# Splitting the router and FFN up-projection weights into high and low float32r parts on GpSimd instead of ScalarE and VectorE

A Trainium2 kernel in raw Bass, reviewed for correctness before it was run.

## The reference

~~~python
import numpy as np
import jax
import jax.numpy as jnp
def _softmax(x, axis=-1):
    return jax.nn.softmax(x, axis=axis)
def _gelu(x):
    return jax.nn.gelu(x, approximate=True)
def _silu(x):
    return jax.nn.silu(x)
def _sigmoid(x):
    return jax.nn.sigmoid(x)
def _layernorm(x, axis=-1, eps=1e-05):
    m = jnp.mean(x, axis=axis, keepdims=True)
    v = jnp.var(x, axis=axis, keepdims=True)
    return (x - m) / jnp.sqrt(v + eps)
def _scatter_add(tgt, idx, src, axis=0):
    return tgt.at[idx].add(src)
def _segment_sum(src, seg, n):
    return jax.ops.segment_sum(src, seg, n)
kernel_name = 'mk_seq_postln_d2_jaxref_r8_3eb1c5'
def setup_inputs(seed: int=0):
    np.random.seed(seed)
    _w = jnp.asarray
    def _L0_attn_setup():
        import jax, jax.numpy as jnp
        import numpy as np
        EPS = 1e-06
        def _rmsnorm(x, scale):
            var = jnp.mean(jnp.square(x), axis=-1, keepdims=True)
            return x * jax.lax.rsqrt(var + EPS) * scale
        key = jax.random.key(seed)
        ks = jax.random.split(key, 6)
        B, S, D, H, Dh = (2, 256, 128, 16, 64)
        x = jax.random.normal(ks[0], (B, S, D), dtype=jnp.float32)
        norm_scale = jnp.ones((D,), dtype=jnp.float32)
        wq = jax.random.normal(ks[1], (D, H, Dh), dtype=jnp.float32) / np.sqrt(D)
        wk = jax.random.normal(ks[2], (D, H, Dh), dtype=jnp.float32) / np.sqrt(D)
        wv = jax.random.normal(ks[3], (D, H, Dh), dtype=jnp.float32) / np.sqrt(D)
        w_out = jax.random.normal(ks[4], (H, Dh, D), dtype=jnp.float32) / np.sqrt(H * Dh)
        b_out = jnp.zeros((D,), dtype=jnp.float32)
        return {'x': x, 'norm_scale': norm_scale, 'wq': wq, 'wk': wk, 'wv': wv, 'w_out': w_out, 'b_out': b_out}
    _L0_attn_in = _L0_attn_setup()
    def _L0_ffn_setup():
        import jax, jax.numpy as jnp
        import numpy as np
        D = 128
        H = 256
        E = 8
        TOP_K = 2
        N_SHARED = 1
        B, S = (2, 128)
        key = jax.random.key(seed)
        ks = jax.random.split(key, 12)
        sc = 0.02
        return {'hidden': jax.random.normal(ks[0], (B, S, D), jnp.float32), 'router_w': jax.random.normal(ks[1], (D, E), jnp.float32) * sc, 'router_b': jnp.zeros((E,), jnp.float32), 'sw1': jax.random.normal(ks[2], (D, H), jnp.float32) * sc, 'sb1': jnp.zeros((H,), jnp.float32), 'sw2': jax.random.normal(ks[3], (H, D), jnp.float32) * sc, 'sb2': jnp.zeros((D,), jnp.float32), 'rw1': jax.random.normal(ks[4], (E, D, H), jnp.float32) * sc, 'rb1': jnp.zeros((E, H), jnp.float32), 'rw2': jax.random.normal(ks[5], (E, H, D), jnp.float32) * sc, 'rb2': jnp.zeros((E, D), jnp.float32)}
    _L0_ffn_in = _L0_ffn_setup()
    def _L1_attn_setup():
        import jax, jax.numpy as jnp
        import numpy as np
        N_HEADS = 16
        SCALE = 8.0
        key = jax.random.key(seed)
        k1, k2, k3, k4 = jax.random.split(key, 4)
        b, n, d_model, inner = (8, 256, 128, 128)
        x = jax.random.normal(k1, (b, n, d_model), dtype=jnp.float32)
        Wqkv = jax.random.normal(k2, (3 * inner, d_model), dtype=jnp.float32) * (1.0 / np.sqrt(d_model))
        Wproj = jax.random.normal(k3, (d_model, inner), dtype=jnp.float32) * (1.0 / np.sqrt(inner))
        bproj = jax.random.normal(k4, (d_model,), dtype=jnp.float32) * 0.01
        return {'x': x, 'Wqkv': Wqkv, 'Wproj': Wproj, 'bproj': bproj}
    _L1_attn_in = _L1_attn_setup()
    def _L1_ffn_setup():
        import jax, jax.numpy as jnp
        import numpy as np
        B, S, D, E, K = (4, 256, 128, 8, 2)
        H = 4 * D
        key = jax.random.key(seed)
        k0, k1, k2, k3 = jax.random.split(key, 4)
        x = jax.random.normal(k0, (B, S, D), dtype=jnp.float32)
        router_w = jax.random.normal(k1, (E, D), dtype=jnp.float32) * 0.02
        w1 = jax.random.normal(k2, (E, H, D), dtype=jnp.float32) * 0.02
        w2 = jax.random.normal(k3, (E, D, H), dtype=jnp.float32) * 0.02
        return {'x': x, 'router_w': router_w, 'w1': w1, 'w2': w2}
    _L1_ffn_in = _L1_ffn_setup()
    _d = {'L0_attn_x': _L0_attn_in['x'], 'L0_attn_norm_scale': _L0_attn_in['norm_scale'], 'L0_attn_wq': _L0_attn_in['wq'], 'L0_attn_wk': _L0_attn_in['wk'], 'L0_attn_wv': _L0_attn_in['wv'], 'L0_attn_w_out': _L0_attn_in['w_out'], 'L0_attn_b_out': _L0_attn_in['b_out'], 'L0_ffn_router_w': _L0_ffn_in['router_w'], 'L0_ffn_router_b': _L0_ffn_in['router_b'], 'L0_ffn_sw1': _L0_ffn_in['sw1'], 'L0_ffn_sb1': _L0_ffn_in['sb1'], 'L0_ffn_sw2': _L0_ffn_in['sw2'], 'L0_ffn_sb2': _L0_ffn_in['sb2'], 'L0_ffn_rw1': _L0_ffn_in['rw1'], 'L0_ffn_rb1': _L0_ffn_in['rb1'], 'L0_ffn_rw2': _L0_ffn_in['rw2'], 'L0_ffn_rb2': _L0_ffn_in['rb2'], 'L1_attn_Wqkv': _L1_attn_in['Wqkv'], 'L1_attn_Wproj': _L1_attn_in['Wproj'], 'L1_attn_bproj': _L1_attn_in['bproj'], 'L1_ffn_router_w': _L1_ffn_in['router_w'], 'L1_ffn_w1': _L1_ffn_in['w1'], 'L1_ffn_w2': _L1_ffn_in['w2']}
    _x0 = _d['L0_attn_x']
    _d['L0_attn_x'] = jax.random.normal(jax.random.fold_in(jax.random.key(seed), 1), (16, 256, 128), dtype=_x0.dtype)
    del _x0
    return _d
def reference(L0_attn_x, L0_attn_norm_scale, L0_attn_wq, L0_attn_wk, L0_attn_wv, L0_attn_w_out, L0_attn_b_out, L0_ffn_router_w, L0_ffn_router_b, L0_ffn_sw1, L0_ffn_sb1, L0_ffn_sw2, L0_ffn_sb2, L0_ffn_rw1, L0_ffn_rb1, L0_ffn_rw2, L0_ffn_rb2, L1_attn_Wqkv, L1_attn_Wproj, L1_attn_bproj, L1_ffn_router_w, L1_ffn_w1, L1_ffn_w2):
    def _L0_attn_ref(x, norm_scale, wq, wk, wv, w_out, b_out):
        import jax, jax.numpy as jnp
        import numpy as np
        EPS = 1e-06
        def _rmsnorm(x, scale):
            var = jnp.mean(jnp.square(x), axis=-1, keepdims=True)
            return x * jax.lax.rsqrt(var + EPS) * scale
        dtype = x.dtype
        softmax_dtype = jnp.float32
        h = _rmsnorm(x, norm_scale)
        q = jnp.einsum('bsd,dhe->bshe', h, wq)
        k = jnp.einsum('bsd,dhe->bshe', h, wk)
        v = jnp.einsum('bsd,dhe->bshe', h, wv)
        head_dim = q.shape[-1]
        scale = head_dim ** (-0.5)
        q = (q * scale).astype(softmax_dtype)
        kf = k.astype(softmax_dtype)
        weights = jnp.einsum('bqhd,bkhd->bhqk', q, kf)
        weights = jax.nn.softmax(weights, axis=-1).astype(dtype)
        new_vals = jnp.einsum('bhqk,bkhd->bqhd', weights, v).astype(dtype)
        out = jnp.einsum('bqhe,hed->bqd', new_vals, w_out) + b_out
        return out
    def _L0_ffn_ref(hidden, router_w, router_b, sw1, sb1, sw2, sb2, rw1, rb1, rw2, rb2):
        import jax, jax.numpy as jnp
        import numpy as np
        D = 128
        H = 256
        E = 8
        TOP_K = 2
        N_SHARED = 1
        B, S = (2, 128)
        b, s, d = hidden.shape
        T = b * s
        flat = hidden.reshape(T, d)
        router_logits = flat @ router_w + router_b
        router_probs = jax.nn.softmax(router_logits, axis=-1)
        topk_probs, topk_idx = jax.lax.top_k(router_probs, TOP_K)
        weights = jnp.zeros_like(router_probs).at[jnp.arange(T)[:, None], topk_idx].add(topk_probs)
        sh = jax.nn.gelu(flat @ sw1 + sb1, approximate=False)
        shared_out = (sh @ sw2 + sb2) / N_SHARED
        h1 = jax.nn.gelu(jnp.einsum('td,edh->teh', flat, rw1) + rb1[None], approximate=False)
        expert_out = jnp.einsum('teh,ehd->ted', h1, rw2) + rb2[None]
        mixed = jnp.einsum('ted,te->td', expert_out, weights)
        return (shared_out + mixed).reshape(b, s, d)
    def _L1_attn_ref(x, Wqkv, Wproj, bproj):
        import jax, jax.numpy as jnp
        import numpy as np
        N_HEADS = 16
        SCALE = 8.0
        b, n, _ = x.shape
        qkv = jnp.einsum('bnm,fm->bnf', x, Wqkv)
        qkv = qkv.reshape(b, n, N_HEADS, -1)
        dh = qkv.shape[3] // 3
        q, k, v = (qkv[..., :dh], qkv[..., dh:2 * dh], qkv[..., 2 * dh:])
        scores = jnp.einsum('bnhd,bngd->bnhg', q, k) / SCALE
        attn = jax.nn.softmax(scores, axis=-1)
        out = jnp.einsum('bnhg,bngd->bnhd', attn, v)
        out = out.reshape(b, n, -1)
        return jnp.einsum('bni,mi->bnm', out, Wproj) + bproj
    def _L1_ffn_ref(x, router_w, w1, w2):
        import jax, jax.numpy as jnp
        import numpy as np
        B, S, D, E, K = (4, 256, 128, 8, 2)
        H = 4 * D
        b, s, d = x.shape
        e = router_w.shape[0]
        logits = jnp.einsum('bsd,ed->bse', x, router_w)
        probs = jax.nn.softmax(logits, axis=-1)
        topk_vals, topk_idx = jax.lax.top_k(probs, K)
        x_flat = x.reshape(b * s, d)
        vals = topk_vals.reshape(b * s, K)
        idx = topk_idx.reshape(b * s, K)
        out = jnp.zeros_like(x_flat)
        for eid in range(e):
            w = jnp.sum(jnp.where(idx == eid, vals, jnp.zeros((), x.dtype)), axis=-1)
            h = jax.nn.gelu(x_flat @ w1[eid].T, approximate=False)
            y = h @ w2[eid].T
            out = out + w[:, None] * y
        return out.reshape(b, s, d)
    x = L0_attn_x
    x = _layernorm(x + _L0_attn_ref(x, L0_attn_norm_scale, L0_attn_wq, L0_attn_wk, L0_attn_wv, L0_attn_w_out, L0_attn_b_out), axis=-1)
    x = _layernorm(x + _L0_ffn_ref(x, L0_ffn_router_w, L0_ffn_router_b, L0_ffn_sw1, L0_ffn_sb1, L0_ffn_sw2, L0_ffn_sb2, L0_ffn_rw1, L0_ffn_rb1, L0_ffn_rw2, L0_ffn_rb2), axis=-1)
    x = _layernorm(x + _L1_attn_ref(x, L1_attn_Wqkv, L1_attn_Wproj, L1_attn_bproj), axis=-1)
    x = _layernorm(x + _L1_ffn_ref(x, L1_ffn_router_w, L1_ffn_w1, L1_ffn_w2), axis=-1)
    return x
_drawn_inputs = setup_inputs
def setup_inputs(seed=0):
    import zlib
    import numpy as np
    out = dict(_drawn_inputs(seed))
    spreads = {'L0_attn_norm_scale': (1.0, 0.2),
     'L0_attn_b_out': (0.0, 0.1),
     'L0_ffn_router_b': (0.0, 0.631),
     'L0_ffn_sb1': (0.0, 0.51),
     'L0_ffn_sb2': (0.0, 0.1),
     'L0_ffn_rb1': (0.0, 0.8),
     'L0_ffn_rb2': (0.0, 0.34)}
    factors = {'L0_ffn_rw1': 6.506,
     'L0_ffn_rw2': 5.839,
     'L1_attn_bproj': 5.695,
     'L1_ffn_router_w': 5.284,
     'L1_ffn_w1': 4.695,
     'L1_ffn_w2': 4.652}
    for name, (base, spread) in spreads.items():
        noise = np.random.default_rng([zlib.crc32(name.encode()), seed]).standard_normal(out[name].shape)
        drawn = base * np.exp(spread * noise) if base else spread * noise
        out[name] = jnp.asarray(drawn.astype(out[name].dtype))
    for name, factor in factors.items():
        out[name] = (out[name] * factor).astype(out[name].dtype)
    return out
~~~

## The kernel before

This version passed the check below.

Parts that the change does not touch are left out, as marked.

~~~python
import concourse.bass as bass
from concourse import mybir
from contextlib import ExitStack
F32 = mybir.dt.float32
F32R = mybir.dt.float32r
ALU = mybir.AluOpType
ACT = mybir.ActivationFunctionType
AX = mybir.AxisListType
P = 128
ROWS, S, D = 16, 256, 128
NT = S // P
H, DH = 16, 64
HP = H // 2
E = 8
HID0, HID1 = 256, 512
M0, M1 = HID0 // P, HID1 // P
NH1, DH1 = 16, 8
SCALE = float(DH) ** -0.5
LN_EPS, RMS_EPS = 1e-5, 1e-6
SPLIT1 = 4
FIRST, LAST = 2, ROWS - 2
FILL_B = {(0, 1): ["D0p2"], (1, 0): ["WT0"], (1, 1): ["D0p3"], (2, 0): ["D0base"], (3, 0): ["X2T"], (3, 1): ["LQ0", "LQ1"]}
FILL_C = {(2, 1): ["D1e0"], (4, 1): ["D1e1"], (5, 1): ["D1e2"], (6, 1): ["D1e3"], (7, 0): ["D1e4"], (7, 1): ["D1e5"]}
def fill_units(it, s, place):
    b, c = 1 <= it <= ROWS, 2 <= it <= ROWS + 1
    return (FILL_B.get((s, place), []) if b else []) + (FILL_C.get((s, place), []) if c else [])
def pe_units(it):
    a, b, c, nxt = it < ROWS, 1 <= it <= ROWS, 2 <= it <= ROWS + 1, it < ROWS - 1
# ... lines 29 to 31 left out
    def put(ring, *names, on=True):
        for name in names if on else ():
            banks = rings.get(ring, [ring])
            order.append((name, banks[turn.get(ring, 0) % len(banks)]))
# ... lines 36 to 40 left out
    for s in range(HP):
        put("S0", f"S{2 * s + 2}", on=a and s + 1 < HP)
        put("S1", f"S{2 * s + 3}", on=a and s + 1 < HP)
        put("A", f"O{s - 1}", on=a and s >= 1)
        put("F", *fill_units(it, s, 0))
        put("T0", f"T{2 * s}", on=a)
        put("T1", f"T{2 * s + 1}", on=a)
        put("A", f"QK{s + 3}", on=a and s + 3 < HP)
        put("A", "HT", on=nxt and s == HP - 2)
        put("F", *fill_units(it, s, 1))
    put("A", f"O{HP - 1}", "OUT", on=a)
# ... lines 52 to 72 left out
PRE = [("HT", "A0"), ("V0", "A1"), ("V1", "A0"), ("V2", "A1"), ("V3", "A0"), ("QK0", "A1"), ("QK1", "A0"), ("S0", "S0"), ("S1", "S1")]
BANKS = ["S0", "S1", "T0", "T1", "A0", "A1", "F0", "F1"]
# ... lines 75 to 86 left out
class Iteration:
# ... lines 88 to 100 left out
    def fill(self, name, before=0):
        bank, n = self.nth[name]
        return self.banks[bank][1], n - before + self.step * self.per[bank]
    def drain(self, name, before=0):
        bank, n = self.nth[name]
        return self.banks[bank][2], n - before + self.step * self.per[bank]
# ... lines 107 to 114 left out
def transformer_blocks(nc, x_in, norm_scale, wq_in, wk_in, wv_in, wo_in, b_out_in,
# ... lines 116 to 118 left out
    with ctx:
        def sb(name, *shape):
            return ctx.enter_context(nc.sbuf_tensor(name, list(shape), F32))
        def split(name, *shape):
            return ctx.enter_context(nc.sbuf_tensor(name, list(shape), F32R))
        def sem(name):
            return ctx.enter_context(nc.semaphore(name))
# ... lines 126 to 129 left out
        bproj = sb("bproj", P, 1, D)
        router0_in_sb = sb("router0_in_sb", P, E)
        router0 = split("router0_hi", P, E), split("router0_lo", P, E)
        router0_b = sb("router0_b", P, 1, E)
        router1 = sb("router1", P, E)
        up0 = split("up0_hi", P, E + 1, HID0), split("up0_lo", P, E + 1, HID0)
        up0_b = sb("up0_b", P, E + 1, M0)
        down0 = sb("down0", P, E + 1, M0, D)
        down0_b = sb("down0_b", E + 1, D)
        wqkv1 = sb("wqkv1", P, 3 * D)
        wproj = sb("wproj", P, D)
        up1 = split("up1_hi", P, SPLIT1, HID1), split("up1_lo", P, SPLIT1, HID1)
        up1_whole = sb("up1_whole", P, E - SPLIT1, HID1)
        down1 = sb("down1", P, E, M1, D)
# ... lines 144 to 178 left out
        projections = [hid1[:, n].rearrange("p m s -> p (m s)") for n in range(3)]
        up0_loaded = hid1[:, 3:6].rearrange("p e m s -> p (e m s)")[:, 0:(E + 1) * HID0].rearrange("p (e h) -> p e h", e=E + 1)
        up1_loaded = hid1[:, 6:8].rearrange("p e m s -> p (e m s)").rearrange("p (e h) -> p e h", e=SPLIT1)
        x4 = sb("x4", P, NT, D)
        logits = [sb(f"logits{i}", P, NT, E) for i in range(2)]
        top8 = [sb(f"top8_{i}", P, NT, 8) for i in range(2)]
        top2 = [sb(f"top2_{i}", P, NT, 8) for i in range(2)]
        marked = [sb(f"marked{i}", P, NT, E) for i in range(2)]
        shifted = [sb(f"shifted{i}", P, NT, E) for i in range(2)]
        rexp = [sb(f"rexp{i}", P, NT, E) for i in range(2)]
        rsum = [sb(f"rsum{i}", P, NT) for i in range(2)]
        gates = [sb(f"gates{i}", P, NT, E + 1) for i in range(2)]
        gates0T = sb("gates0T", E + 1, S)
        stats = [sb(f"stats{i}", P, NT, 6) for i in range(4)]
        mv = [sb(f"mv{i}", P, NT, 2) for i in range(4)]
        var_eps = [sb(f"var_eps{i}", P, NT) for i in range(4)]
        std_inv = [sb(f"std_inv{i}", P, NT) for i in range(4)]
        banks = {}
        for n in BANKS:
            t = ctx.enter_context(nc.psum_tensor(f"bank_{n}", [P, 512], F32))
            banks[n] = (t, sem(f"filled_{n}"), sem(f"drained_{n}"))
        loaded = [sem(f"loaded{i}") for i in range(5)]
        consts_ready = sem("consts_ready")
        weights_rounded = sem("weights_rounded")
        weights_split = sem("weights_split")
        up_rounded = sem("up_rounded")
        up_split = sem("up_split")
        qk_rounded = sem("qk_rounded")
        x_loaded = sem("x_loaded")
        sq_ready = sem("sq_ready")
        rms_ready = sem("rms_ready")
        h_ready = sem("h_ready")
        xplus_ready = sem("xplus_ready")
        probs_ready = sem("probs_ready")
        max_ready = sem("max_ready")
        stats_ready = [sem(f"stats_ready{i}") for i in range(4)]
        std_ready = [sem(f"std_ready{i}") for i in range(4)]
        ln_ready = [sem(f"ln_ready{i}") for i in range(4)]
        shifted_ready = [sem(f"shifted_ready{i}") for i in range(2)]
        rexp_ready = [sem(f"rexp_ready{i}") for i in range(2)]
        gates_ready = sem("gates_ready")
        x2plus_ready = sem("x2plus_ready")
        score_ready = sem("score_ready")
        exp1_ready = sem("exp1_ready")
        prod_ready = sem("prod_ready")
        pv1_ready = sem("pv1_ready")
        ao_ready = sem("ao_ready")
        stored = sem("stored")
        def run(eng, body, before=None):
            if before:
# ... lines 229 to 235 left out
        def settled(eng, step):
            eng.drain()
        def half(i):
            return slice(i * NH1 // 2, (i + 1) * NH1 // 2)
        def head_pairs(t, hs):
            full = [P, hs.stop - hs.start, NH1, DH1]
            return (qkv1[:, t, hs, 0, :].rearrange("p h (a d) -> p h a d", a=1).broadcast_to(full),
                    qkv1[:, t, :, 1, :].rearrange("p (a g) d -> p a g d", a=1).broadcast_to(full))
        n_loads = [0] * 5
        def wait_weights(eng, v, group):
            first = {0: -1, 1: -1, 2: 0, 3: 1, 4: 1}[group]
            if v.it == first:
                eng.wait_ge(loaded[group], n_loads[group])
        block = ctx.enter_context(nc.Block())
        @block.sync
        def _(sp):
            def load(group, dst, src):
                sp.dma_start(dst, src).then_inc(loaded[group], 16)
                n_loads[group] += 16
            def load_x(row):
                sp.dma_start(x_row[:], x_in[row, :, :].rearrange("(t p) d -> p t d", p=P)).then_inc(x_loaded, 16)
# ... lines 257 to 259 left out
            sp.dma_start(nscale[:], norm_scale.rearrange("(p a) -> p a", a=1)).then_inc(stored, 16)
            for group, dst, src in zip((0, 1, 1), projections, (wv_in, wq_in, wk_in)):
                load(group, dst, src.rearrange("d h e -> d (h e)"))
            load(1, b_out[:, 0, :], replicate(b_out_in, D))
            load(2, wo[:], wo_in.rearrange("h e d -> (h e) d").rearrange("(s p) d -> p s d", p=P))
            load(2, router0_b[:, 0, :], replicate(router0_b_in, E))
            load(2, router0_in_sb[:], router0_in)
            load(2, up0_b[:, 0:E, :], rb1_in)
            load(2, up0_b[:, E, :], sb1_in)
            load(2, up0_loaded[:, 0:E, :], rw1_in.rearrange("e d h -> d e h"))
            load(2, up0_loaded[:, E, :], sw1_in)
            load(3, down0[:, 0:E, :, :].rearrange("p e k d -> p (e k) d"), rw2_in.rearrange("e h d -> (e h) d").rearrange("(k p) d -> p k d", p=P))
            load(3, down0[:, E, :, :], sw2_in.rearrange("(k p) d -> p k d", p=P))
# ... lines 273 to 277 left out
            load(4, router1[:], router1_in)
            load(4, up1_loaded, w1_in[:, 0:SPLIT1, :])
            load(4, up1_whole[:], w1_in[:, SPLIT1:E, :])
            load(4, down1[:], w2_in)
# ... lines 282 to 286 left out
                if v.c:
                    sp.wait_ge(ln_ready[3], v.at(2, 1, 1))
                    sp.dma_start(out[v.it - 2 + v.step, :, :].rearrange("(t p) d -> p t d", p=P), x4[:]).then_inc(stored, 16)
            run(sp, body)
            sp.wait_ge(stored, 16 * (ROWS + 1))
        @block.gpsimd
        def _(pool):
            g = nc.gpsimd
            g.memset(ident[:], 0.0).then_inc(consts_ready, 1)
            pool.wait_ge(consts_ready, 1)
            g.affine_select(out=ident[:], in_=ident[:], compare_op=ALU.not_equal, fill=1.0, base=0,
                            pattern=[[-1, P]], channel_multiplier=1)
            g.memset(minus_half[:], -0.5)
            g.memset(table_load[:], 0.0)
            for i in range(2):
                g.memset(top2[i][:], -3.0e38)
                g.memset(gates[i][:, :, E:E + 1], 1.0)
            g.memset(ln_eps[:], LN_EPS)
            g.memset(rms_eps[:], RMS_EPS)
            g.memset(one_over_d[:], 1.0 / D).then_inc(consts_ready, 1)
            pool.wait_ge(consts_ready, 2)
            pool.wait_ge(loaded[1], n_loads[1])
            def inverse_std(v, i, lag):
                pool.wait_ge(stats_ready[i], v.at(lag, 1, 1))
                settled(pool, g.tensor_tensor(var_eps[i][:], mv[i][:, :, 1], ln_eps[:], ALU.add))
                g.tensor_tensor(std_inv[i][:], var_eps[i][:], minus_half[:], ALU.pow).then_inc(std_ready[i], 1)
            def rms(v):
                pool.wait_ge(sq_ready, v.at(-1, 1, 1))
                settled(pool, g.tensor_tensor(mean_sq[:], sum_sq[:], one_over_d[:], ALU.mult))
                settled(pool, g.tensor_tensor(mean_sq[:], mean_sq[:], rms_eps[:], ALU.add))
                g.tensor_tensor(rms_inv[:], mean_sq[:], minus_half[:], ALU.pow).then_inc(rms_ready, 1)
            def plus(v):
                pool.wait_ge(x_loaded, v.at(-1, 16, 16))
                if v.a:
                    pool.wait_ge(*v.drain("OUT"))
                g.tensor_tensor(x_plus[:], x_row[:], b_out[:, 0:1, :].broadcast_to([P, NT, D]), ALU.add).then_inc(xplus_ready, 1)
            def head_product(v):
                for t, i in ((0, 1), (1, 0), (1, 1)):
                    if (t, i) != (1, 1):
                        pool.wait_ge(*v.drain(f"LQ{t}"))
                    q, k = head_pairs(t, half(i))
                    settled(pool, g.tensor_tensor(prod[:, t, half(i)], q, k, ALU.mult))
                    ins = add_pairs(prod[:, t, half(i)], DH1)
                    if i == 1:
                        ins.then_inc(prod_ready, 1)
            def add_pairs(x, n):
                return g.tensor_tensor(x[:, :, :, 0:n // 2], x[:, :, :, 0:n // 2], x[:, :, :, n // 2:n], ALU.add)
            def value_product(v, t, halves=(0, 1)):
                pool.wait_ge(exp1_ready, v.at(1, NT, t + 1))
                for i in halves:
                    ins = g.tensor_tensor(
                        pv1[:, t, half(i)], score1[:, t, half(i)].rearrange("p h (a g) -> p h a g", a=1).broadcast_to([P, 8, DH1, NH1]),
                        qkv1[:, t, :, 2, :].rearrange("p g (a d) -> p a d g", a=1).broadcast_to([P, 8, DH1, NH1]), ALU.mult)
                    if t == 0:
                        pool.drain()
                    ins = add_pairs(pv1[:, t, half(i)], NH1) if t == 0 else ins
                    ins.then_inc(pv1_ready, 1)
            def body(v):
                if v.next:
                    rms(v)
                if v.b:
                    wait_weights(pool, v, 3)
                    inverse_std(v, 1, 1)
                    pool.wait_ge(ln_ready[1], v.at(1, 1, 1))
                    g.tensor_tensor(x3[:], x2[:], bproj[:, 0:1, :].broadcast_to([P, NT, D]), ALU.add).then_inc(x2plus_ready, 1)
                    head_product(v)
                    value_product(v, 0)
                    value_product(v, 1, (0,))
                if v.a:
                    inverse_std(v, 0, 0)
                if v.b:
                    value_product(v, 1, (1,))
                if v.c:
                    inverse_std(v, 3, 2)
                if v.b:
                    inverse_std(v, 2, 1)
                if v.next:
                    plus(v)
            def before(v):
                rms(v)
                plus(v)
            run(pool, body, before)
        @block.scalar
        def _(act):
            sc = nc.scalar
            def squares_of(v):
                act.wait_ge(x_loaded, v.at(-1, 16, 16))
                for t in range(NT):
                    ins = sc.activation(h_row[:, t, :], x_row[:, t, :], ACT.Square, accum_out=sum_sq[:, t:t + 1])
                ins.then_inc(sq_ready, 1)
            def copy_out(v, name, dst, src):
                act.wait_ge(*v.fill(name))
                sc.activation(dst, src, ACT.Copy).then_inc(v.drain(name)[0], 1)
            def v_out(v, n):
                t, half = n // 2, n % 2
# ... lines 382 to 384 left out
            def qk_out(v, s):
                act.wait_ge(*v.fill(f"QK{s}"))
                sc.activation(qk_hi[:, s % 2], v.bank(f"QK{s}")[:, :].rearrange("p (a n) -> p a n", a=2), ACT.Copy).then_inc(qk_rounded, 1)
            def softmax_exp(v, h):
                unit = v.previous() if h < 2 else v
                act.wait_ge(max_ready, v.at(0, H, h + 1))
                for t in range(NT):
                    ins = sc.activation(probs[:, h // 2 % 2, h % 2, t, :], unit.bank(f"S{h}")[:, t * S:(t + 1) * S], ACT.Exp,
                                        bias=neg_max[:, h, t:t + 1],
                                        accum_out=row_sum[:, h // 2 % 2, h % 2 * NT + t:h % 2 * NT + t + 1])
                ins.then_inc(unit.drain(f"S{h}")[0], 1)
            def probsT_out(v, h):
                copy_out(v, f"T{h}", probsT[:, h % 2], v.bank(f"T{h}")[:, :].rearrange("p (k q) -> p k q", k=NT))
            def router_exp(v, i):
                lag = i + 1
                act.wait_ge(shifted_ready[i], v.at(lag, 1, 1))
                sc.activation(rexp[i][:], shifted[i][:], ACT.Exp).then_inc(rexp_ready[i], 1)
            def head_exp(v, t):
                act.wait_ge(score_ready, v.at(1, NT, t + 1))
                sc.activation(score1[:, t], score1[:, t], ACT.Exp, scale=1.0 / 8.0).then_inc(exp1_ready, 1)
            def gelu0(v, u):
                act.wait_ge(*v.fill(f"U0_{u}"))
                for m in range(M0):
                    ins = sc.activation(hid0[:, u, m, :], v.bank(f"U0_{u}")[:, m * S:(m + 1) * S], ACT.Gelu,
                                        bias=up0_b[:, u, m:m + 1])
                ins.then_inc(v.drain(f"U0_{u}")[0], 1)
            def gelu1(v, u):
                act.wait_ge(*v.fill(f"U1_{u}"))
                e, m = u // 2, u % 2 * 2
                sc.activation(hid1[:, e, m:m + 2, :], v.bank(f"U1_{u}")[:, :].rearrange("p (m n) -> p m n", m=2),
                              ACT.Gelu).then_inc(v.drain(f"U1_{u}")[0], 1)
            def transposed_probs(v, s):
                probsT_out(v, 2 * s)
                probsT_out(v, 2 * s + 1)
            def round_up_weights(n):
                if n == 0:
                    act.wait_ge(loaded[2], n_loads[2])
                    sc.activation(router0[0][:], router0_in_sb[:], ACT.Copy)
                    sc.activation(up0[0][:], up0_loaded, ACT.Copy).then_inc(up_rounded, 1)
                else:
                    act.wait_ge(loaded[4], n_loads[4])
                    sc.activation(up1[0][:], up1_loaded, ACT.Copy).then_inc(up_rounded, 1)
            def body(v):
                if v.b:
                    router_exp(v, 0)
                if v.a:
                    softmax_exp(v, 0)
                    softmax_exp(v, 1)
                    qk_out(v, 2)
                if v.c:
                    router_exp(v, 1)
                for s in range(HP):
                    if v.a and s == HP - 2:
                        o_out(v, s - 1)
                        transposed_probs(v, s)
                    if v.a and s + 1 < HP:
                        softmax_exp(v, 2 * s + 2)
                    if v.b and s == 3:
                        copy_out(v, "X2T", x2T[:], v.bank("X2T")[:, 0:S])
                    if v.a and s + 1 < HP:
                        softmax_exp(v, 2 * s + 3)
                    if v.a and s >= 1 and s != HP - 2:
                        o_out(v, s - 1)
                    if v.b and s == 1:
                        copy_out(v, "WT0", gates0T[:], v.bank("WT0")[0:E + 1, 0:S])
                    if v.a and s != HP - 2:
                        transposed_probs(v, s)
                    if v.a and s + 3 < HP:
                        qk_out(v, s + 3)
                    if v.b and s == 3:
                        for t in range(NT):
                            copy_out(v, f"LQ{t}", qkv1[:, t].rearrange("p h c d -> p (h c d)"), v.bank(f"LQ{t}")[:, 0:3 * D])
                    if v.next and s == 1:
                        squares_of(v)
                    if v.it == 0 and s in (2, 4):
                        round_up_weights(s // 2 - 1)
                    if v.b and s == 5:
                        head_exp(v, 0)
                if v.b:
                    head_exp(v, 1)
                if v.a:
                    o_out(v, HP - 1)
                sc.activation(table_load[:], table_load[:], ACT.Gelu)
                if v.next:
                    v_out(v, 0)
                    v_out(v, 1)
                if v.a:
                    for u in range(E + 1):
                        if v.b and u in (0, E // NT):
                            act.wait_ge(ao_ready, v.at(1, NT, u // (E // NT) + 1))
                        gelu0(v, u)
                if v.next:
                    v_out(v, 2)
                    v_out(v, 3)
                if v.b:
                    for u in range(2 * E):
                        gelu1(v, u)
            def before(v):
                squares_of(v)
                act.wait_ge(consts_ready, 2)
                for group, w, (w_hi, _), scale in zip((0, 1, 1), projections, (wv, wq, wk), (1.0, SCALE, 1.0)):
                    act.wait_ge(loaded[group], n_loads[group])
                    sc.activation(w_hi[:], w, ACT.Copy, scale=scale).then_inc(weights_rounded, 1)
                for n in range(4):
                    v_out(v, n)
            run(act, body, before)
        @block.vector
        def _(dve):
# ... lines 493 to 498 left out
                                 AX.X, ALU.max, negate=True).then_inc(max_ready, 1)
            def normalise(v, s):
                unit = v.previous() if s == 0 else v
                for j in range(2):
                    dve.wait_ge(*unit.drain(f"S{2 * s + j}"))
                settled(dve, ve.reciprocal(row_inv[:, s % 2, :], row_sum[:, s % 2, :]))
                for j in range(2):
                    for t in range(NT):
                        n = j * NT + t
                        ins = ve.tensor_scalar(probs[:, s % 2, j, t, :], probs[:, s % 2, j, t, :], row_inv[:, s % 2, n:n + 1],
                                               None, ALU.mult)
                    ins.then_inc(probs_ready, 1)
            def lower_qk(v, s):
                if s >= 2:
                    dve.wait_ge(qk_rounded, v.at(0, HP - 2, s - 1))
                ve.tensor_tensor(qk_lo[:, s % 2], v.bank(f"QK{s}")[:, :].rearrange("p (a n) -> p a n", a=2),
                                 qk_hi[:, s % 2].bitcast(F32), ALU.subtract).then_inc(v.drain(f"QK{s}")[0], 1)
            def split_weights(n):
                (w_hi, w_lo), scale = (wv, wq, wk)[n], (1.0, SCALE, 1.0)[n]
                dve.wait_ge(weights_rounded, n + 1)
                ve.scalar_tensor_tensor(w_lo[:], projections[n], scale, w_hi[:].bitcast(F32), ALU.mult, ALU.subtract).then_inc(weights_split, 1)
            def split_up_weights(n):
                dve.wait_ge(up_rounded, n + 1)
                if n == 0:
                    ve.tensor_tensor(router0[1][:], router0_in_sb[:], router0[0][:].bitcast(F32), ALU.subtract)
                up, whole = ((up0, up0_loaded), (up1, up1_loaded))[n]
                ve.tensor_tensor(up[1][:], whole, up[0][:].bitcast(F32), ALU.subtract).then_inc(up_split, 1)
            def first_pair(v, s):
                dve.wait_ge(*v.fill(f"QK{s}"))
                settled(dve, ve.tensor_copy(qk_hi[:, s], v.bank(f"QK{s}")[:, :].rearrange("p (a n) -> p a n", a=2)))
                lower_qk(v, s)
            def ln_stats(v, i, y, lag):
                for t in range(NT):
                    settled(dve, ve.bn_stats(stats[i][:, t, :], y[:, t, :]))
                for t in range(NT):
                    ins = ve.bn_aggr(mv[i][:, t, :], stats[i][:, t, :])
                ins.then_inc(stats_ready[i], 1)
            def ln_apply(v, i, x, lag):
                dve.wait_ge(std_ready[i], v.at(lag, 1, 1))
                for t in range(NT):
                    ins = ve.tensor_scalar(x[:, t, :], x[:, t, :], mv[i][:, t, 0:1], std_inv[i][:, t:t + 1],
                                           ALU.subtract, ALU.mult)
                ins.then_inc(ln_ready[i], 1)
            def route(v, i):
                for t in range(NT):
                    settled(dve, ve.max(top8[i][:, t, :], logits[i][:, t, :]))
                settled(dve, ve.tensor_copy(top2[i][:, :, 0:2], top8[i][:, :, 0:2]))
                for t in range(NT):
                    settled(dve, ve.match_replace(marked[i][:, t, :], top2[i][:, t, :], logits[i][:, t, :], -3.0e38))
                ve.tensor_tensor(shifted[i][:], logits[i][:], top8[i][:, :, 0:1].broadcast_to([P, NT, E]),
                                 ALU.subtract).then_inc(shifted_ready[i], 1)
                settled(dve, ve.tensor_tensor(marked[i][:], marked[i][:], logits[i][:], ALU.not_equal))
            def gate(v, i, lag):
# ... lines 552 to 560 left out
            def mix(v, name, i, experts, acc, first):
                dve.wait_ge(*v.fill(name))
                y = v.bank(name)[:, 0:len(experts) * NT * D].rearrange("p (j t d) -> p j t d", j=len(experts), t=NT)
                for j, e in enumerate(experts):
                    src = first if e == 0 else acc
                    for t in range(NT):
                        ins = ve.scalar_tensor_tensor(acc[:, t, :], y[:, j, t, :], gates[i][:, t, e:e + 1], src[:, t, :],
                                                      ALU.mult, ALU.add)
                    if e == experts[-1]:
                        ins.then_inc(v.drain(name)[0], 1)
                    settled(dve, ins)
            def head_product(v):
                dve.wait_ge(*v.drain("LQ0"))
                q, k = head_pairs(0, half(0))
                settled(dve, ve.tensor_tensor(prod[:, 0, half(0)], q, k, ALU.mult))
            def head_sum(v, t, i):
                if (t, i) != (0, 0):
                    dve.wait_ge(prod_ready, v.at(1, NT, t + 1))
                n = DH1 if (t, i) == (0, 0) else DH1 // 2
                settled(dve, ve.reduce_sum(score1[:, t, half(i)], prod[:, t, half(i), :, 0:n], AX.X))
            def head_shift(v, t):
                settled(dve, ve.reduce_max(max1[:], score1[:, t], AX.X))
                ve.tensor_tensor(score1[:, t], score1[:, t], max1[:].rearrange("p (h a) -> p h a", a=1).broadcast_to([P, NH1, NH1]),
                                 ALU.subtract).then_inc(score_ready, 1)
            def head_softmax_sum(v, t):
                dve.wait_ge(exp1_ready, v.at(1, NT, t + 1))
# ... lines 587 to 601 left out
            def input_transposed(v):
                dve.wait_ge(*v.fill("HT"))
                settled(dve, ve.tensor_scalar(hT[0][:], v.bank("HT")[:, 0:S], nscale[:, 0:1], None, ALU.mult))
                ve.scalar_tensor_tensor(hT[1][:], v.bank("HT")[:, 0:S], nscale[:, 0:1], hT[0][:].bitcast(F32),
                                        ALU.mult, ALU.subtract).then_inc(v.drain("HT")[0], 1)
            def residual(v, name, y, x):
                dve.wait_ge(*v.fill(name))
                ve.tensor_tensor(y[:], v.bank(name)[:, 0:NT * D].rearrange("p (t d) -> p t d", t=NT),
                                 x[:], ALU.add).then_inc(v.drain(name)[0], 1)
                dve.drain()
            def transposed_out(v, name, xT=None, halves=None):
                dve.wait_ge(*v.fill(name))
# ... lines 614 to 618 left out
                if halves:
                    settled(dve, ins)
                    ins = ve.tensor_tensor(halves[1][:], source, halves[0][:].bitcast(F32), ALU.subtract)
                ins.then_inc(v.drain(name)[0], 1)
            def fill_out(v, s, place):
                for name in fill_units(v.it, s, place):
# ... lines 625 to 632 left out
            def body(v):
# ... lines 634 to 637 left out
                    normalise(v, 0)
                for s in range(HP):
                    if v.b and s == 3:
                        ln_apply(v, 1, x2, 1)
                    if v.a and s + 1 < HP:
                        head_max(v, 2 * s + 2)
                        head_max(v, 2 * s + 3)
                    if v.a and s + 2 < HP:
                        lower_qk(v, s + 2)
                    if v.b and s == 0:
                        mix(v, "D0p1", 0, (2, 3), x2, x1)
                    if s not in (0, 3, HP - 1):
                        fill_out(v, s - 1, 1)
                    fill_out(v, s, 0)
                    if v.a and s + 1 < HP:
                        normalise(v, s + 1)
                    if v.c and s == 1:
                        gate(v, 1, 2)
                        dve.wait_ge(stored, v.at(2, 16, 16))
                    if s in (2, HP - 2):
                        fill_out(v, s, 1)
                    if v.it == 0 and s in (2, 4):
                        split_up_weights(s // 2 - 1)
                    if v.next and s == 3:
                        input_norm(v)
                    if v.next and s == HP - 2:
                        input_transposed(v)
                    if v.b and s == 4:
                        head_product(v)
                    if v.b and s in (5, 6):
                        head_sum(v, s - 5, 0)
                        head_sum(v, s - 5, 1)
                        head_shift(v, s - 5)
                if v.b:
                    head_softmax_sum(v, 0)
                fill_out(v, HP - 1, 1)
                if v.b:
                    head_mix(v, 0, 0)
                if v.a:
                    dve.wait_ge(xplus_ready, v.at(0, 1, 1))
                    residual(v, "OUT", x1, x_plus)
                    ln_stats(v, 0, x1, 0)
                if v.b:
                    head_mix(v, 0, 1)
# ... lines 682 to 700 left out
                if v.a:
                    dve.wait_ge(*v.fill("R0"))
                    ve.tensor_tensor(logits[0][:], v.bank("R0")[:, 0:NT * E].rearrange("p (t e) -> p t e", t=NT),
                                     router0_b[:, 0:1, :].broadcast_to([P, NT, E]), ALU.add).then_inc(v.drain("R0")[0], 1)
                    dve.drain()
                if v.c:
                    ln_apply(v, 3, x4, 2)
# ... lines 708 to 717 left out
                if v.b:
                    dve.wait_ge(*v.fill("R1"))
                    ve.tensor_copy(logits[1][:], v.bank("R1")[:, 0:NT * E].rearrange("p (t e) -> p t e", t=NT)).then_inc(v.drain("R1")[0], 1)
                    dve.drain()
                    route(v, 1)
                if v.next:
# ... lines 724 to 738 left out
        def _(pe):
# ... lines 740 to 747 left out
            def wait_drained(v, name, source):
                if v.nth[source][0] != v.nth[name][0]:
                    pe.wait_ge(*v.drain(source))
            def parts(pair, columns):
                return pair[0][:, columns], pair[1][:, columns]
# ... lines 753 to 757 left out
            def unit(v, name):
# ... lines 759 to 775 left out
                if name[0] == "S":
                    h = int(name[1:])
                    s, r = h // 2, slice(h % 2 * DH, h % 2 * DH + DH)
                    if s == 1:
                        pe.wait_ge(*v.previous().drain("QK1"))
                    else:
                        wait_drained(v, name, f"QK{s}")
                    for t in range(NT):
# ... lines 784 to 799 left out
                if name == "OUT":
                    for t in range(NT):
                        for s in range(HP):
                            if t == 0 and s == HP - 1:
                                wait_drained(v, name, f"O{s}")
                            ins = te.matmul(bank[:, tokens(t)], oT[:, s, tokens(t)], wo[:, s, :], start=s == 0, stop=s == HP - 1)
                    return ins
                if name[0] == "O":
                    s = int(name[1:])
                    for j in range(2):
                        pe.wait_ge(*v.drain(f"T{2 * s + j}"))
                    for k in range(NT):
                        for j in range(2):
# ... lines 813 to 828 left out
                if name in ("R0", "R1"):
                    for t in range(NT):
                        out = bank[:, t * E:(t + 1) * E]
                        if name == "R0":
                            ins = products(out, parts(x1T, tokens(t)), parts(router0, slice(0, E)))
                        else:
                            ins = te.matmul(out, x3T[:, tokens(t)], router1[:], start=True, stop=True)
                    return ins
# ... lines 837 to 839 left out
                if name[:3] == "U0_":
                    e = int(name[3:])
                    if e == 0:
                        wait_drained(v, name, "X1T")
                        if v.it == 0:
                            pe.wait_ge(up_split, 1)
                    for m in range(M0):
                        ins = products(bank[:, m * S:(m + 1) * S], (up0[0][:, e, tokens(m)], up0[1][:, e, tokens(m)]), parts(x1T, slice(0, S)))
                    return ins
                if name[:3] == "U1_":
                    u = int(name[3:])
                    if u == 0:
                        wait_drained(v, name, "X3T")
                        if v.it == 1:
                            pe.wait_ge(up_split, 2)
                    for m in range(2):
                        out, columns = bank[:, m * S:(m + 1) * S], tokens(u % 2 * 2 + m)
                        if u // 2 < SPLIT1:
                            ins = products(out, (up1[0][:, u // 2, columns], up1[1][:, u // 2, columns]), parts(x3T_parts, slice(0, S)))
                        else:
                            ins = te.matmul(out, up1_whole[:, u // 2 - SPLIT1, columns], x3T[:], start=True, stop=True)
                    return ins
# ... lines 862 to 889 left out
            def body(v):
                for name, bank in (pe_units(v.it) if v.it >= 0 else PRE):
                    free, count = v.drain(name, before=1)
                    if v.it > 0 or count:
# ... lines 894 to 896 left out
def kernel(**inputs):
# ... lines 898 to 916 left out
    args = [nc.dram_tensor(k, v.shape, mb.dt.from_np(v.dtype), kind="ExternalInput").ap() for k, v in arrays.items()]
    out = nc.dram_tensor("out", (16, 256, 128), mb.dt.from_np(np.dtype("float32")), kind="ExternalOutput").ap()
# ... lines 919 to 922 left out
~~~

## The change

The first-row iteration spends ScalarE and VectorE time rounding `router0`, `up0` and `up1` to float32r and computing the remainders. This version moves both steps to GpSimd. A helper there waits for the weight group, copies to the high half, drains, subtracts into the low half and raises `up_split`, so `up_rounded` disappears. GpSimd's opening wait for load group 1 moves to `plus`, the place that reads `b_out`.

~~~diff
--- before.py
+++ after.py
@@ -200,9 +200,8 @@
         loaded = [sem(f"loaded{i}") for i in range(5)]
         consts_ready = sem("consts_ready")
         weights_rounded = sem("weights_rounded")
         weights_split = sem("weights_split")
-        up_rounded = sem("up_rounded")
         up_split = sem("up_split")
         qk_rounded = sem("qk_rounded")
         x_loaded = sem("x_loaded")
         sq_ready = sem("sq_ready")
@@ -304,19 +303,27 @@
             g.memset(ln_eps[:], LN_EPS)
             g.memset(rms_eps[:], RMS_EPS)
             g.memset(one_over_d[:], 1.0 / D).then_inc(consts_ready, 1)
             pool.wait_ge(consts_ready, 2)
-            pool.wait_ge(loaded[1], n_loads[1])
             def inverse_std(v, i, lag):
                 pool.wait_ge(stats_ready[i], v.at(lag, 1, 1))
                 settled(pool, g.tensor_tensor(var_eps[i][:], mv[i][:, :, 1], ln_eps[:], ALU.add))
                 g.tensor_tensor(std_inv[i][:], var_eps[i][:], minus_half[:], ALU.pow).then_inc(std_ready[i], 1)
+            def split_up_weights(group, *weights):
+                pool.wait_ge(loaded[group], n_loads[group])
+                for whole, (w_hi, _) in weights:
+                    g.tensor_copy(w_hi[:], whole)
+                pool.drain()
+                for whole, (w_hi, w_lo) in weights:
+                    ins = g.tensor_tensor(w_lo[:], whole, w_hi[:].bitcast(F32), ALU.subtract)
+                ins.then_inc(up_split, 1)
             def rms(v):
                 pool.wait_ge(sq_ready, v.at(-1, 1, 1))
                 settled(pool, g.tensor_tensor(mean_sq[:], sum_sq[:], one_over_d[:], ALU.mult))
                 settled(pool, g.tensor_tensor(mean_sq[:], mean_sq[:], rms_eps[:], ALU.add))
                 g.tensor_tensor(rms_inv[:], mean_sq[:], minus_half[:], ALU.pow).then_inc(rms_ready, 1)
             def plus(v):
+                wait_weights(pool, v, 1)
                 pool.wait_ge(x_loaded, v.at(-1, 16, 16))
                 if v.a:
                     pool.wait_ge(*v.drain("OUT"))
                 g.tensor_tensor(x_plus[:], x_row[:], b_out[:, 0:1, :].broadcast_to([P, NT, D]), ALU.add).then_inc(xplus_ready, 1)
@@ -341,10 +348,14 @@
                         pool.drain()
                     ins = add_pairs(pv1[:, t, half(i)], NH1) if t == 0 else ins
                     ins.then_inc(pv1_ready, 1)
             def body(v):
+                if v.it == 0:
+                    split_up_weights(2, (router0_in_sb[:], router0), (up0_loaded, up0))
                 if v.next:
                     rms(v)
+                if v.it == 0:
+                    split_up_weights(4, (up1_loaded, up1))
                 if v.b:
                     wait_weights(pool, v, 3)
                     inverse_std(v, 1, 1)
                     pool.wait_ge(ln_ready[1], v.at(1, 1, 1))
@@ -415,16 +426,8 @@
                               ACT.Gelu).then_inc(v.drain(f"U1_{u}")[0], 1)
             def transposed_probs(v, s):
                 probsT_out(v, 2 * s)
                 probsT_out(v, 2 * s + 1)
-            def round_up_weights(n):
-                if n == 0:
-                    act.wait_ge(loaded[2], n_loads[2])
-                    sc.activation(router0[0][:], router0_in_sb[:], ACT.Copy)
-                    sc.activation(up0[0][:], up0_loaded, ACT.Copy).then_inc(up_rounded, 1)
-                else:
-                    act.wait_ge(loaded[4], n_loads[4])
-                    sc.activation(up1[0][:], up1_loaded, ACT.Copy).then_inc(up_rounded, 1)
             def body(v):
                 if v.b:
                     router_exp(v, 0)
                 if v.a:
@@ -455,10 +458,8 @@
                         for t in range(NT):
                             copy_out(v, f"LQ{t}", qkv1[:, t].rearrange("p h c d -> p (h c d)"), v.bank(f"LQ{t}")[:, 0:3 * D])
                     if v.next and s == 1:
                         squares_of(v)
-                    if v.it == 0 and s in (2, 4):
-                        round_up_weights(s // 2 - 1)
                     if v.b and s == 5:
                         head_exp(v, 0)
                 if v.b:
                     head_exp(v, 1)
@@ -516,14 +517,8 @@
             def split_weights(n):
                 (w_hi, w_lo), scale = (wv, wq, wk)[n], (1.0, SCALE, 1.0)[n]
                 dve.wait_ge(weights_rounded, n + 1)
                 ve.scalar_tensor_tensor(w_lo[:], projections[n], scale, w_hi[:].bitcast(F32), ALU.mult, ALU.subtract).then_inc(weights_split, 1)
-            def split_up_weights(n):
-                dve.wait_ge(up_rounded, n + 1)
-                if n == 0:
-                    ve.tensor_tensor(router0[1][:], router0_in_sb[:], router0[0][:].bitcast(F32), ALU.subtract)
-                up, whole = ((up0, up0_loaded), (up1, up1_loaded))[n]
-                ve.tensor_tensor(up[1][:], whole, up[0][:].bitcast(F32), ALU.subtract).then_inc(up_split, 1)
             def first_pair(v, s):
                 dve.wait_ge(*v.fill(f"QK{s}"))
                 settled(dve, ve.tensor_copy(qk_hi[:, s], v.bank(f"QK{s}")[:, :].rearrange("p (a n) -> p a n", a=2)))
                 lower_qk(v, s)
@@ -655,10 +650,8 @@
                         gate(v, 1, 2)
                         dve.wait_ge(stored, v.at(2, 16, 16))
                     if s in (2, HP - 2):
                         fill_out(v, s, 1)
-                    if v.it == 0 and s in (2, 4):
-                        split_up_weights(s // 2 - 1)
                     if v.next and s == 3:
                         input_norm(v)
                     if v.next and s == HP - 2:
                         input_transposed(v)
~~~

## The check

The check is the build for the chip, then a run in the instruction-level simulator with its race detector on. The run must end, and the outputs must be finite and agree with the reference within bounds. The ways it can end:

A. it passes
B. a data race: two accesses to the same memory (SBUF, PSUM or DRAM) that nothing orders, a PSUM bank conflict among them
C. a semaphore race: a wait that different increments can meet, or an increment or clear that is not ordered with a wait and can change what the wait sees
D. deadlock or hang: instructions wait on each other for ever, whether the build finds the cycle, the simulator stops, or the run times out
E. NaN or inf turns up in an output or on the way
F. wrong values: finite, but they differ from the reference by more than the check allows
G. a read of memory that was never written or still holds another tile's data, or an access out of bounds
H. the build refuses the kernel: no space, an operand or instruction that the hardware rules do not allow, or a check of the builder such as low-precision accumulation
I. the chip stops the program with an error

## The review, before the run

**Split on GpSimd, read after write.** `g.tensor_copy(w_hi[:], whole)` is followed by `pool.drain()` before the subtraction reads `w_hi`. The Trainium skill's "GPSIMD Engine Reference" warns that program order does not order the eight cores. The drain covers that, and `value_product` already uses the same form. The elementwise split also stays within each core's own partitions.

**Counts.** `up_split` gets two increments, one per call, both from GpSimd and in order. PE waits for 1 at `U0_0` in iteration 0 and for 2 at `U1_0` in iteration 1. The `v.it == 0` tests fall before `FIRST = 2`, as the removed ones did. No wait on `up_rounded` remains.

**`router0` (the place in the synchronisation to trust least).** The `R0` branch shows no wait on `up_split`. Formerly VectorE wrote the low half and also drained `X1T`. Now the order must come through GpSimd.
- GpSimd runs both splits before `inverse_std(v, 0, 0)`, which contains a drain and then raises `std_ready[0]`.
- `ln_apply` for x1 waits on that semaphore, and `x1T` is made from the normalised x1.
- `R0` therefore follows the split even if it is issued before `U0_0`.

**Waits that ScalarE lost.** ScalarE used to wait on `loaded[2]` and `loaded[4]`.
- `up0_b`, the bias in `gelu0`, is now covered through `fill("U0_0")`, PE's `up_split` wait and GpSimd's `loaded[2]` wait.
- `router0_b` on VectorE follows `R0`.
- `wo` in `OUT` shows no wait of its own in the visible branch. GpSimd waits on `loaded[2]` before `rms(v)`. VectorE's `input_norm` needs that result, and `HT` at s = 6 precedes `OUT` on PE, so the order holds without a hidden wait.
- The group 4 weights are first used in iteration 1, after GpSimd passed `loaded[4]` in iteration 0.

**Staging in `hid1`.** `up0_loaded` uses 2304 of the 3072 elements in `hid1[:, 3:6]`. `up1_loaded` fills the 2048 of `hid1[:, 6:8]`. The projections occupy indices 0 to 2, so nothing overlaps. `gelu1` overwrites `hid1` in iteration 1 only after `fill("U1_0")`, and PE issues that unit after `up_split` reaches 2. GpSimd's reads are then finished.

**`b_out`.** `plus` now calls `wait_weights(pool, v, 1)`, which fires when `v.it == -1`. The prologue has that value: PE selects `PRE` for negative iterations, and `v.at(-1, 16, 16)` must give 16 there. `rms` in the prologue reads only constants and `sum_sq`, covered by `consts_ready` and `sq_ready`.

**Deadlock.** GpSimd adds waits on DMA groups only. The visible group 2 loads have no waits between them, and the group 4 loads stand before the per-row body. Row 1's `rms` comes before the group 4 wait, so VectorE's `input_norm` at s = 3 does not wait for group 4. No engine needed by those loads waits on GpSimd before it issues them.

**Shapes and operands.** The shapes are [128, 8], [128, 9, 256] and [128, 4, 512] on both sides. Everything is in SBUF, so the ban on GpSimd access to PSUM does not apply. `bitcast(F32)` is used as in the removed code.

**Numerics.** The difference `whole - hi` is taken in fp32 and rounded into the low half, as before. The open question is whether GpSimd accepts a float32r destination and rounds into it as ScalarE and VectorE did. No visible line has GpSimd writing float32r before this change. A refusal would fail the build. A store without rounding would leave `w_lo` at zero and lose precision in the router, possibly changing top-2 choices. The output is declared float32r, so an ordinary cast on write is the likely behaviour. This carries the most remaining risk.

Chances: A 0.79, B 0.06, C 0.01, D 0.02, E 0.01, F 0.05, G 0.01, H 0.05, I 0.00.

Forecast: A.

## The result

The version passed the check.

## Why

The pass is one run of the whole version, so each explanation below is read from the code. No run leaves a part out.

**High half before low half.** The helper writes `g.tensor_copy(w_hi[:], whole)`, then calls `pool.drain()`, then subtracts with `w_hi[:].bitcast(F32)` as an operand. The drain orders the write before the read on GpSimd. Both steps are elementwise over the same partitions, so no core reads what another core wrote. Without the drain the read would rest on program order alone, a race candidate (not run).

**Increments against waits.** `split_up_weights` is called twice, both under `v.it == 0`, and each call ends in one `ins.then_inc(up_split, 1)`. PE waits for 1 before `U0_0` in iteration 0 and for 2 before `U1_0` in iteration 1. One increment per weight instead of per call would have made three. The count could then have reached 1 before `up0`'s low half was written, so the wait would no longer vouch for it, and `U0_0` would rest on other routes such as the `std_ready[0]` one below (not run).

**`router0`.** The `R0` branch has no wait on `up_split`. At least two routes can order it. If PE issues `U0_0` first, that wait covers it; the PE order is left out. Otherwise, GpSimd finishes the split before `inverse_std(v, 0, 0)`. Its `settled` drains before the instruction that raises `std_ready[0]`, and `ln_apply` waits on that semaphore before x1 is normalised for `x1T`. Placing the split after `inverse_std(v, 0, 0)` would remove the second route and leave PE's issue order as the one route visible (not run).

**Staging inside `hid1`.** `up0_loaded` lies in `hid1[:, 3:6]` and uses 9 × 256 = 2304 of 3 × 1024 elements. `up1_loaded` lies in `hid1[:, 6:8]` and uses 4 × 512 = 2048. ScalarE's `gelu1` first overwrites `hid1` in iteration 1, after `act.wait_ge(*v.fill(f"U1_{u}"))`. PE fills `U1_0` only after `pe.wait_ge(up_split, 2)`, so GpSimd's last read is over. That wait is not the sole protection: `gelu1` in iteration 1 also follows iteration 0's `gelu0` on ScalarE, whose input descends through x1T from `std_ready[0]`, and GpSimd raises that semaphore after a drain that follows both splits. With the wait left at 1, this route would still order the reads before the overwrite (not run).

**Waits that went away.** ScalarE no longer waits on `loaded[2]`, yet `gelu0` reads `up0_b`, a group 2 load. The order now runs from GpSimd's `loaded[2]` wait through `up_split` and PE's `U0_0` to ScalarE's wait on the fill. The wait for `b_out` moved to `wait_weights(pool, v, 1)`, which is emitted only when `v.it == -1`. `before` calls `plus`, so the pass fits a prologue with that value; the body of `run` is left out.

**No cycle.** The split's own waits are on DMA groups alone, and row 1's `rms` comes before the group 4 wait.

**float32r on GpSimd.** The build accepted the copy and the subtraction into float32r tiles, and the outputs stayed within bounds. The pass does not show whether the stored high half is rounded as ScalarE rounded it, or how large the low half is. The margin to the bounds is not shown, nor whether the version is faster.

## On a chip

The pass leaves open whether GpSimd on a chip rounds an fp32 value into a float32r tile as the simulator does; nothing shown settles it. Timing is open too: the Trainium skill's SBUF page says GpSimd shares a port pair with VectorE, so these large copies and subtractions may block VectorE or be blocked by it.

## The review in hindsight

The forecast was right. The deciding step was tracing what each removed wait had covered besides its own tensor: `up0_b` through the `U0_0` fill, `router0` through `std_ready[0]`, and `hid1` through `up_split` reaching 2. It also rightly kept its largest doubt for GpSimd writing float32r, which no visible earlier line did. The build accepted it.

One argument was firmer than its support. For `wo` the review says the order holds "without a hidden wait", by way of `input_norm` and `HT`. The bodies of `input_norm` and of PE's `HT` unit are left out, so the links from `rms_ready` to `input_norm` and on to `HT` rest on names. `wait_weights` has an entry for group 2 in iteration 0, so an explicit wait may also exist in the left-out lines. The conclusion agrees with the pass, but that route is only probable.

## What to carry to other kernels

When work moves to another engine, list every tensor the removed semaphore waits protected, including those loaded in the same group but read elsewhere, and find a new chain for each. Count increments per call against every wait value. Where the staging area is reused later, follow the first overwriter back to the last reader on the new engine. A passing run shows that a write dtype new to an engine is accepted by the build and the simulator, not that it rounds the same way.
